# A change to a kernel

A Trainium2 kernel in raw Bass. Each change is traced through the code before it is run; then its result is given, and at the end why.

## The inputs

From the reference program:

~~~python
kernel_name = 'mk_xattn_ffn_d1_seqx_r8_8ed88a'
~~~

The reference program's inputs, by name, type and shape:

~~~text
x: float32 [8, 56, 128]
ctx_1024: float32 [8, 1500, 128]
L0_xattn_Wq: float32 [128, 1024]
L0_xattn_Wkv: float32 [128, 2048]
L0_xattn_Wo: float32 [1024, 128]
L0_xattn_g_in: float32 [128]
L0_xattn_g_out: float32 [128]
L0_xattn_null_kv: float32 [2, 64]
L0_ffn_w_gate: float32 [512, 128]
L0_ffn_w_up: float32 [512, 128]
L0_ffn_w_down: float32 [128, 512]
~~~

## The kernel

This version passes the check below. Parts that the changes do not touch are left out, as marked.

~~~python
from contextlib import ExitStack
import concourse.bass as bass
from concourse import mybir
ALU = mybir.AluOpType
ACT = mybir.ActivationFunctionType
AX = mybir.AxisListType
F32 = mybir.dt.float32
F32R = mybir.dt.float32r
BF16 = mybir.dt.bfloat16
P = 128
B, N, D = 8, 56, 128
M = 1500
H, DH = 16, 64
INNER = H * DH
FF = 512
PAIRS = H // 2
QT = P // H
TILES = N // QT
ROWS = TILES * P
CH, CR = 12, 125
BANK, BANKS = 500, 3
CB = CH // BANKS
NB = 2
GROUPS = B // NB
GR = NB * N
SLOTS = NB * TILES
# ... lines 27 to 30 left out
ROUND = 1.5 * 2.0 ** 23
SCALE = DH ** -0.5
START = [("copy", "wqT0", ("probsT", 0)), ("copy", "wqT1", ("probsT", 1)),
         ("copy", "wkT0", ("probsT", 2)), ("copy", "wkT1", ("probsT", 0)),
         ("copy", "wf0", ("probsT", 1)), ("copy", "wf1", ("probsT", 2)),
         ("copy", "wf2", ("probsT", 0)), ("copy", "wf3", ("probsT", 1)),
         ("split", "ct0", ("scores", 0)), ("split", "ct1", ("scores", 1)), ("split", "ct2", ("scores", 2)),
         ("read", "xT", ("attn", 0)), ("read", "wnk", ("side", 0)),
         ("split", "qk0", ("scores", 0)), ("read", "n0", ("attn", 0)),
         ("split", "qk1", ("scores", 1)), ("read", "n1", ("side", 0)),
# ... lines 41 to 45 left out
FOLD = [(8, 0, "qk0"), (8, 1, "qk1"), (9, 0, "qk2"), (9, 1, "qk3")]
FINISH = [(6, 1, "u0"), (7, 0, "u1"), (7, 1, "o"), (10, 1, "xt"), (11, 0, "gate"), (11, 1, "up"),
          (13, 0, "ht"), (13, 1, "down")]
WEIGHTS = [(3, 1, "wsum"), (5, 0, "wgT"), (6, 0, "wuT"), (7, 0, "wdT"), (7, 1, "nvoT"), (10, 1, "nvo")]
# ... lines 50 to 55 stand in the diff
def steps_at(kind, u, place):
    steps = WEIGHTS if kind == "first" else FINISH
    if kind == "last":
        steps = steps + [x for x in PREP if x[0] < TILES]
    else:
        steps = steps + FOLD + (PREP_FIRST if kind == "first" else PREP)
    return [n for s, p, n in steps if (s, p) == (u, place)]
def steps_of(kind):
    return [n for u in range(SLOTS) for place in (0, 1) for n in steps_at(kind, u, place)]
N_FIRST, N_MIDDLE = len(steps_of("first")), len(steps_of("middle"))
N_SPLIT = len(PREP) + len(FOLD)
class Sides:
    def __init__(self, kind, g):
        self.n = self.split = 0
        self.base = 0 if kind == "first" else N_FIRST + N_MIDDLE * (g - 1)
        self.split_base = N_SPLIT * g
        if kind == "end":
# ... lines 73 to 77 left out
def part_columns(kind, j, second):
    at = P * (TA_LAST if kind == "last" and j == NB - 1 else TA)
    return (at, ROWS) if second else (0, at)
def last_bank_at(v):
    return 2 * (v % AHEAD)
def wait(eng, semaphore, value):
    if isinstance(value, int) and value <= 0:
        return
    eng.wait_ge(semaphore, value)
# ... lines 87 to 90 left out
def build(nc, x, ctx, Wq, Wkv, Wo, g_in, g_out, null_kv, w_gate, w_up, w_down,
          identity, query_of, half_of, head_window, head_of, out):
    with ExitStack() as stack:
# ... lines 94 to 97 left out
        def sem(name):
            return stack.enter_context(nc.semaphore(name))
        scores = psum("scores", [P, BANKS, 512])
        probsT = psum("probsT", [P, CH, P])
# ... lines 102 to 107 stand in the diff
        ctxT_hi = sb("ctxT_hi", [P, 2, M], F32R)
        ctxT_lo = sb("ctxT_lo", [P, 2, M], F32R)
        qk_hi = sb("qk_hi", [P, 2, ROWS], F32R)
        qk_lo = sb("qk_lo", [P, 2, ROWS], F32R)
        qk_next = sb("qk_next", [P, ROWS])
        probs = sb("probs", [P, 2, M + 4])
        pT_hi = sb("pT_hi", [P, CH, ROWS], F32R)
        pT_lo = sb("pT_lo", [P, CH, ROWS], F32R)
        attnT = sb("attnT", [P, NB * ROWS])
        null_probs = sb("null_probs", [P, GROUPS * SLOTS])
        null_sel = sb("null_sel", [P, SLOTS, QT])
# ... lines 119 to 124 left out
        ff_q = sb("ff_q", [P, FF], BF16)
        work = sb("work", [P, 9 * D])
        uT = work[:, 0:PAIRS * GR].rearrange("p (h n) -> p h n", h=PAIRS)
        x2 = work[:, 0:D]
        hqT = work[:, D:3 * D].bitcast(BF16).rearrange("p (k n) -> p k n", n=P)
        yq = work[:, 3 * D:3 * D + D // 2].bitcast(BF16)
        yqT = work[:, 3 * D + D // 2:4 * D].bitcast(BF16)
        hidden = work[0:GR, 4 * D:8 * D]
        z = work[:, 8 * D:9 * D]
        ident = sb("ident", [P, P])
# ... lines 135 to 161 left out
        rstd = sb("rstd", [P, GROUPS])
# ... lines 163 to 170 left out
        wmean = sb("wmean", [P, 3])
# ... lines 172 to 190 left out
        side_filled = sem("side_filled")
        side_drained = sem("side_drained")
        side_rounded = sem("side_rounded")
        side_tanh = sem("side_tanh")
# ... lines 195 to 198 left out
        maxima_found = sem("maxima_found")
        neg_max_ready = sem("neg_max_ready")
        exp_done = sem("exp_done")
# ... lines 202 to 207 stand in the diff
        pT_hi_ready = sem("pT_hi_ready")
        pT_lo_ready = sem("pT_lo_ready")
        attn_ready = sem("attn_ready")
        attn_drained = sem("attn_drained")
# ... lines 212 to 218 left out
        rounding_asked = sem("rounding_asked")
        pool_step = sem("pool_step")
        scales_ready = sem("scales_ready")
        null_sel_ready = sem("null_sel_ready")
        rows_quantised = sem("rows_quantised")
# ... lines 224 to 237 left out
        def _(sp):
            sp.dma_start(xin[0:GR, :, :], x_rows.rearrange("(g p) d -> p g d", p=GR)).then_inc(x_loaded, 16)
            sp.dma_start(ident[:], identity).then_inc(ident_loaded, 16)
            sp.dma_start(wq, Wq).then_inc(wq_loaded, 16)
            sp.dma_start(wk, Wkv[:, 0:INNER]).then_inc(wk_loaded, 16)
            sp.dma_start(raw[0:CR, :, :], ctx_v[0]).then_inc(ctx_loaded, 16)
# ... lines 244 to 250 left out
            def load(batch, transposed, count):
# ... lines 252 to 255 left out
                sp.dma_start(raw[0:CR, :, :], src).then_inc(ctx_loaded, 16)
            def store(group, kind):
                down = Sides(kind, group + 1).base + \
                    (steps_of(kind).index("down") if kind != "end" else len(FINISH) - 1)
                sp.wait_ge(side_drained, down + 1)
# ... lines 261 to 291 left out
        def _(pool):
# ... lines 293 to 296 left out
            def split_low(batch, par):
                pool.wait_ge(ctx_split, 2 * batch + 1)
                pool.tensor_tensor(ctx_lo[0:CR, par, :, :], raw[0:CR, :, :], ctx_hi[0:CR, par, :, :].bitcast(F32),
                                   ALU.subtract).then_inc(ctx_split, 1)
# ... lines 301 to 304 left out
            def normalise(g, u):
                s, par = SLOTS * g + u, u % 2
# ... lines 307 to 309 left out
                pool.tensor_tensor(null_out, probs[:, par, M:M + 1], inv, ALU.mult).then_inc(probs_ready, 1)
                pool.tensor_scalar(probs[:, par, 0:M], probs[:, par, 0:M], inv, 1.0, ALU.mult, ALU.mult
                                   ).then_inc(probs_ready, 1)
# ... lines 313 to 338 left out
            def round_weights(k):
                w = raw_ffn[:, k * FF:(k + 1) * FF]
                pool.wait_ge(scales_found, 1)
                pool.tensor_scalar(w, w, wscale[:, k:k + 1], ROUND, ALU.mult, ALU.add).then_inc(weights_step, 1)
                pool.wait_ge(weights_step, k + 1)
                pool.tensor_scalar(w, w, -ROUND, 1.0, ALU.add, ALU.mult).then_inc(weights_rounded, 1)
            def round_rows(grp):
                pool.wait_ge(rounding_asked, 2 * grp + 1)
                carry()
                pool.tensor_scalar(z[0:GR, :], z[0:GR, :], rstd[0:GR, 0:1], f[0:GR, 3:4], ALU.mult, ALU.mult
                                   ).then_inc(pool_step, 1)
                pool.wait_ge(pool_step, POOL_OPS * grp + 1)
                carry()
                pool.tensor_scalar(z[0:GR, :], z[0:GR, :], ROUND, 1.0, ALU.add, ALU.mult).then_inc(pool_step, 1)
                pool.wait_ge(pool_step, POOL_OPS * grp + 2)
                carry()
                pool.tensor_scalar(yq[0:GR, :], z[0:GR, :], -ROUND, 1.0, ALU.add, ALU.mult
                                   ).then_inc(rows_quantised, 1)
            def scales(grp):
                pool.tensor_scalar(f[0:GR, 4:5], wmean[0:GR, 0:1], f[0:GR, 7:8], 0.5, ALU.mult, ALU.mult
                                   ).then_inc(pool_step, 1)
                pool.wait_ge(pool_step, POOL_OPS * grp + 3)
                carry()
                pool.tensor_scalar(f[0:GR, 5:6], wmean[0:GR, 1:2], f[0:GR, 7:8], f[0:GR, 4:5],
                                   ALU.mult, ALU.mult).then_inc(scales_ready, 1)
            def round_hidden(grp):
                pool.wait_ge(rounding_asked, 2 * grp + 2)
                carry()
                pool.tensor_scalar(hidden, hidden, f[0:GR, 3:4], ROUND, ALU.mult, ALU.add).then_inc(pool_step, 1)
                pool.wait_ge(pool_step, POOL_OPS * grp + 4)
                carry()
                pool.tensor_scalar(ff_q[0:GR, :], hidden, -ROUND, 1.0, ALU.add, ALU.mult
                                   ).then_inc(rows_quantised, 1)
# ... lines 372 to 377 left out
            group("first", 0)
            with pool.Fori(1, GROUPS - 1) as g:
                group("middle", g)
# ... lines 381 to 389 stand in the diff
                s = SLOTS * g + u - 2
                v, b = (u - 2) % TILES, NB * g + (u - 2) // TILES
                act.wait_ge(probsT_ready, s + 1)
# ... lines 393 to 398 stand in the diff
                nc.scalar.copy(pT_hi[0:CR, LATE_C:CH, TA * P:(TA + 1) * P], probsT[0:CR, LATE_C:CH, :]
                               ).then_inc(late_hi_ready, 1)
            def exps(g, u):
                s, par = SLOTS * g + u, u % 2
                act.wait_ge(neg_max_ready, s + 1)
                for k in range(BANKS):
                    n, at = (BANK + 1, last_bank_at(u % TILES)) if k == BANKS - 1 else (BANK, 0)
                    nc.scalar.activation(probs[:, par, k * BANK:k * BANK + n], scores[:, k, at:at + n], ACT.Exp,
                                         bias=neg_max[:, par:par + 1],
                                         accum_out=part_sum[:, par, k:k + 1]).then_inc(exp_done, 1)
            def round_qk(k, bank, rounded):
                e, h = k // 2, HEADS * (k % 2)
# ... lines 411 to 418 stand in the diff
                if name in ("ct0", "ct1", "ct2"):
                    k = int(name[2])
                    nc.scalar.copy(ctxT_hi[:, par, k * BANK:(k + 1) * BANK], side[:, 0:BANK]
                                   ).then_inc(side_rounded, 1)
                elif name[0:2] == "qk":
                    if name == "qk0":
                        act.wait_ge(qk_split, 2 * g + 2)
# ... lines 426 to 432 stand in the diff
                elif name == "gate":
                    act.wait_ge(scales_ready, g)
                    nc.scalar.activation(hidden, side[0:GR, :], ACT.Tanh, scale=f[0:GR, 4:5]).then_inc(side_tanh, 1)
                elif name == "ht":
                    nc.scalar.copy(hqT[:, :, 0:GR], side16[:, 0:FF].rearrange("p (k n) -> p k n", n=P)[:, :, 0:GR]
                                   ).then_inc(side_drained, 1)
                elif name in ("wgT", "wuT", "wdT"):
                    dst = {"wgT": ff_gate, "wuT": ff_up, "wdT": ff_down}[name]
                    nc.scalar.copy(dst[:], side16[:, 0:FF]).then_inc(side_drained, 1)
# ... lines 442 to 446 left out
            def drain_attn(kind, g, u):
                j, v = divmod(u, TILES)
                b = NB * g + j - 1
                second = v == 5
                act.wait_ge(attn_ready, 2 * b + 1 + second)
                base = ROWS * ((j + 1) % 2)
                lo, hi = part_columns(kind if u >= SLOTS else "", (j + 1) % 2, second)
                nc.scalar.copy(attnT[:, base + lo:base + hi], attn[:, 0:hi - lo]).then_inc(attn_drained, 1)
            def group(kind, g):
                sides = Sides(kind, g)
# ... lines 457 to 476 left out
            for n, (lane, name, bank) in enumerate(START):
# ... lines 478 to 481 left out
                if name[0:2] in ("wq", "wk"):
                    dst = wqT if name[1] == "q" else wkT
                    nc.scalar.copy(dst[:, 4 * k:4 * k + 4, :].rearrange("p h d -> p (h d)"), bank_of(bank)
                                   ).then_inc(start_copied, 1)
                elif name[0:2] == "wf":
                    if k == 0:
                        act.wait_ge(ctx_loaded, 16)
                        nc.scalar.copy(ctx_hi[0:CR, 0, :, :], raw[0:CR, :, :]).then_inc(ctx_split, 1)
                    nc.scalar.activation(fold[:, 4 * k:4 * k + 4, :].rearrange("p h d -> p (h d)"), bank_of(bank),
                                         ACT.Copy, scale=SCALE).then_inc(start_copied, 1)
                elif name[0:2] == "ct":
                    nc.scalar.copy(ctxT_hi[:, 0, k * BANK:(k + 1) * BANK], bank_of(bank)[:, 0:BANK]
                                   ).then_inc(start_rounded, 1)
                else:
                    round_qk(k, bank_of(bank), start_rounded)
            group("first", 0)
# ... lines 498 to 510 stand in the diff
                s, par = SLOTS * g + u, u % 2
                dve.wait_ge(scores_ready, 2 * s + 1)
                dve.tensor_reduce(part_max[:, par, 0:1], scores[:, 0:2, 0:BANK], AX.XY, ALU.max
                                  ).then_inc(maxima_found, 1)
            def max_last(g, u):
                s, par = SLOTS * g + u, u % 2
                dve.wait_ge(scores_ready, 2 * s + 2)
                at = last_bank_at(u % TILES)
                dve.tensor_reduce(part_max[:, par, 1:2], scores[:, 2, at:at + BANK + 1], AX.X, ALU.max
                                  ).then_inc(maxima_found, 1)
                dve.wait_ge(maxima_found, 2 * s + 2)
                dve.tensor_reduce(neg_max[:, par:par + 1], part_max[:, par, :], AX.X, ALU.max, negate=True
                                  ).then_inc(neg_max_ready, 1)
            def invert_sums(g, u):
                s, par = SLOTS * g + u, u % 2
                dve.wait_ge(exp_done, BANKS * (s + 1))
                dve.tensor_reduce(row_sum[:, par:par + 1], part_sum[:, par, :], AX.X, ALU.add).then_inc(sum_found, 1)
                dve.wait_ge(sum_found, s + 1)
                dve.reciprocal(inv_sum[:, par:par + 1], row_sum[:, par:par + 1]).then_inc(inv_ready, 1)
            def low_part(g, u):
                s, v = SLOTS * g + u - 2, (u - 2) % TILES
                dve.wait_ge(pT_hi_ready, s + 1)
                c = LATE_C if v == TA else CH
# ... lines 534 to 539 stand in the diff
                dve.tensor_tensor(pT_lo[0:CR, LATE_C:CH, cols], probsT[0:CR, LATE_C:CH, :],
                                  pT_hi[0:CR, LATE_C:CH, cols].bitcast(F32), ALU.subtract).then_inc(late_lo_ready, 1)
            def split_high(batch, par):
                dve.wait_ge(ctx_loaded, 16 * (batch + 1))
                wait(dve, attn_ready, 2 * (batch - 1))
                dve.tensor_copy(ctx_hi[0:CR, par, :, :], raw[0:CR, :, :]).then_inc(ctx_split, 1)
            fin = [0, 0]
            def step(ins):
                fin[1] += 1
                ins.then_inc(finish_step, 1)
            def chain(ins):
                step(ins)
                dve.wait_ge(finish_step, FINISH_OPS * fin[0] + fin[1])
            def moments(src):
                chain(dve.bn_stats(stats[0:GR, 0, :], src))
                dve.memset(f[0:GR, 15:16], 0.0)
                chain(dve.bn_aggr(f[0:GR, 0:2], stats[0:GR, 0, :]))
                dve.tensor_scalar(ve[0:GR, 0:1], f[0:GR, 1:2], EPS, None, ALU.add).then_inc(root_asked, 1)
            def stable_norm(n):
# ... lines 559 to 561 left out
                dve.tensor_scalar(z[0:GR, :], o, f[0:GR, 3:4], None, ALU.mult).then_inc(side_drained, 1)
            def norm_moments(n):
                dve.wait_ge(side_drained, n + 1)
                moments(z[0:GR, :])
            def residual(grp):
                chain(dve.scalar_tensor_tensor(z[0:GR, :], z[0:GR, :], f[0:GR, 0:1], gout[0:GR, :],
                                               ALU.subtract, ALU.mult))
                dve.wait_ge(root_done, 2 + 2 * grp + 1)
                chain(dve.scalar_tensor_tensor(x2[0:GR, :], z[0:GR, :], rstd[0:GR, 0:1], row(xin, grp),
                                               ALU.mult, ALU.add))
                moments(x2[0:GR, :])
            def centre():
                chain(dve.tensor_scalar(z[0:GR, :], x2[0:GR, :], f[0:GR, 0:1], None, ALU.subtract))
                chain(dve.tensor_reduce(f[0:GR, 2:3], z[0:GR, :], AX.X, ALU.max, apply_absolute_value=True))
            def quantise_rows(grp):
                dve.wait_ge(root_done, 2 + 2 * grp + 2)
                chain(dve.tensor_scalar(f[0:GR, 6:7], f[0:GR, 2:3], rstd[0:GR, 0:1], EPS, ALU.mult, ALU.max))
                chain(dve.tensor_scalar(f[0:GR, 7:8], f[0:GR, 6:7], 1.0 / 127.0, None, ALU.mult))
                dve.reciprocal(f[0:GR, 3:4], f[0:GR, 7:8]).then_inc(rounding_asked, 1)
            def hidden_size():
                chain(dve.tensor_reduce(f[0:GR, 2:3], hidden, AX.X, ALU.max, apply_absolute_value=True))
            def quantise_hidden():
# ... lines 584 to 589 stand in the diff
                elif u == 9:
                    centre()
                elif u == 12:
                    quantise_hidden()
# ... lines 594 to 600 left out
            def low_ctxT(k, par, bank, drained):
                cols = slice(k * BANK, (k + 1) * BANK)
                dve.tensor_tensor(ctxT_lo[:, par, cols], bank[:, 0:BANK], ctxT_hi[:, par, cols].bitcast(F32),
                                  ALU.subtract).then_inc(drained, 1)
            def low_qk(k, bank, drained):
                e, h = k // 2, HEADS * (k % 2)
                src = bank[:, 0:HEADS * GR].rearrange("p (h j t i) -> p h j t i", h=HEADS, j=NB, i=QT)
                dve.tensor_tensor(by_head(qk_lo[:, 0, :], e)[:, h:h + HEADS], src[:, :, 0],
                                  by_head(qk_hi[:, 0, :], e)[:, h:h + HEADS].bitcast(F32), ALU.subtract
                                  ).then_inc(drained, 1)
# ... lines 611 to 618 stand in the diff
                    if name[0] == "c":
                        low_ctxT(int(name[2]), par, side, side_drained)
                    else:
                        dve.wait_ge(qk_stashed, 4 * (g + 1) + int(name[2]) + 1)
                        low_qk(int(name[2]), side, side_drained)
                elif name == "wsum":
                    dve.wait_ge(side_filled, n + 1)
                    dve.tensor_scalar(wmean[:], side[:, 0:3], 1.0 / (FF * D), EPS, ALU.mult, ALU.max
                                      ).then_inc(side_drained, 1)
                    dve.wait_ge(side_drained, n + 1)
                    dve.reciprocal(wscale[:], wmean[:]).then_inc(scales_found, 1)
                elif name in ("nvoT", "nvo"):
                    dve.wait_ge(side_filled, n + 1)
                    dve.tensor_copy(nvo[:], side[:, 0:D]).then_inc(side_drained, 1)
                elif name == "u0":
                    dve.wait_ge(probs_ready, 2 * SLOTS * g)
                    cols = null_probs[:, SLOTS * grp:SLOTS * g] if isinstance(grp, int) else \
                        null_probs[:, bass.ds(grp * SLOTS, SLOTS)]
                    dve.tensor_tensor(null_sel[:], cols.unsqueeze(2).broadcast_to((P, SLOTS, QT)),
                                      sel[:].unsqueeze(1).broadcast_to((P, SLOTS, QT)), ALU.mult
                                      ).then_inc(null_sel_ready, 1)
                elif name == "o":
                    fin[0], fin[1] = grp, 0
                    dve.wait_ge(side_filled, n + 1)
                    stable_norm(n)
                elif name == "gate":
                    dve.wait_ge(side_tanh, grp + 1)
                    dve.scalar_tensor_tensor(hidden, hidden, 1.0, side[0:GR, :], ALU.add, ALU.mult
# ... lines 647 to 653 stand in the diff
                    dve.wait_ge(side_filled, n + 1)
                    wait(dve, out_written, 16 * grp)
                    dve.wait_ge(finish_step, FINISH_OPS * grp + fin[1])
                    dve.scalar_tensor_tensor(result[0:GR, :], side[0:GR, 0:D], f[0:GR, 8:9], x2[0:GR, :],
                                             ALU.mult, ALU.add).then_inc(side_drained, 1)
            def clip_weights(k):
                dve.wait_ge(weights_rounded, k + 1)
                if k > 0:
                    dve.wait_ge(side_filled, steps_of("first").index(("wgT", "wuT")[k - 1]) + 1)
                dve.tensor_scalar(ff_q[:], raw_ffn[:, k * FF:(k + 1) * FF], 1.0, -1.0, ALU.min, ALU.max
                                  ).then_inc(weights_quantised, 1)
            def group(kind, g):
                sides = Sides(kind, g)
                o_step = sides.base + (steps_of(kind).index("o") if kind != "first" else 0)
                for u in range(SLOTS):
                    j, v = divmod(u, TILES)
# ... lines 670 to 675 left out
                    if "up" in steps_at(kind, u, 1):
                        side_step("up", sides, g, (j + 1) % 2)
                    if kind != "first" or u >= 2:
                        low_part(g, u)
                    for name in steps_at(kind, u, 1):
                        if name in SPLIT:
                            side_step(name, sides, g, (j + 1) % 2)
# ... lines 683 to 687 left out
                    if v == TILES - 1 and not (kind == "last" and j == NB - 1):
                        split_high(NB * g + j + 1, (j + 1) % 2)
                    for name in steps_at(kind, u, 1):
                        if name not in SPLIT and name != "up":
                            side_step(name, sides, g, (j + 1) % 2)
                    if kind != "first":
# ... lines 694 to 699 stand in the diff
                    steps[0] += 1
                    ins.then_inc(start_step, 1)
                dve.wait_ge(start_step, steps[0])
            def start_moments(src):
                start_chain([dve.bn_stats(stats[0:GR, k, :], src[0:GR, k, :]) for k in range(GROUPS)])
                start_chain([dve.bn_aggr(mv[0:GR, k, :], stats[0:GR, k, :]) for k in range(GROUPS)])
                dve.tensor_scalar(ve[0:GR, :], mv[0:GR, :, 1], EPS, None, ALU.add).then_inc(root_asked, 1)
# ... lines 707 to 709 left out
            start_chain([dve.tensor_scalar(xw[:, k, :], xin[0:GR, k, :], mv[0:GR, k, 0:1], rstd[0:GR, k:k + 1],
                                           ALU.subtract, ALU.mult) for k in range(GROUPS)])
            start_chain([dve.tensor_reduce(mxs[0:GR, :], xw, AX.X, ALU.max)])
            start_chain([dve.reciprocal(ve[0:GR, :], mxs[0:GR, :])])
            start_chain([dve.tensor_scalar(xw[:, k, :], xw[:, k, :], ve[0:GR, k:k + 1], None, ALU.mult)
# ... lines 715 to 717 left out
            dve.tensor_copy(ident16[:], ident[:]).then_inc(xn_ready, 1)
            dve.wait_ge(small_loaded, SMALL)
            dve.tensor_scalar(halves[:], halves[:], null_k[:, 0:1], None, ALU.mult).then_inc(xn_ready, 1)
            dve.wait_ge(root_done, 2)
            for k in range(GROUPS):
                dve.tensor_scalar(xw[:, k, :], xw[:, k, :], mv[0:GR, k, 0:1], rstd[0:GR, k:k + 1],
                                  ALU.subtract, ALU.mult).then_inc(xn_ready, 1)
            names = [name for _, name, _ in START]
            for n in map(names.index, VECTOR_ORDER):
                lane, name, bank = START[n]
# ... lines 728 to 730 left out
                if name == "wnk":
                    dve.tensor_scalar(wnk, src[:, 0:H], SCALE, None, ALU.mult).then_inc(start_read, 1)
# ... lines 733 to 737 left out
                elif name == "n1":
                    slots = GROUPS * SLOTS
                    dve.tensor_tensor(null_rows, src[:, 0:GROUPS * GR].rearrange("p (s i) -> p s i", i=QT),
                                      sel[:].unsqueeze(1).broadcast_to((P, slots, QT)), ALU.mult
                                      ).then_inc(start_read, 1)
                    dve.wait_ge(start_read, 4)
                    dve.tensor_reduce(null_scores[:], null_rows, AX.X, ALU.add).then_inc(start_read, 1)
# ... lines 745 to 750 left out
                        dve.wait_ge(qk_stashed, k + 1)
                        low_qk(k, src, start_split)
            group("first", 0)
# ... lines 754 to 761 stand in the diff
                    norm_moments(sides.base + sides.n - 1)
# ... lines 763 to 773 stand in the diff
                nc.tensor.matmul(out_ap, high, m_high, start=start, stop=False)
                nc.tensor.matmul(out_ap, high, m_low, start=False, stop=False)
                return nc.tensor.matmul(out_ap, low, m_high, start=False, stop=stop)
            def score_banks(g, u, banks, prepared_at):
                j, v = divmod(u, TILES)
                s, par = SLOTS * g + u, j % 2
                if v == 0:
                    wait(pe, side_drained, prepared_at - (j == 0 and 0 in banks))
                    if j == 1 and 0 in banks:
                        pe.wait_ge(qk_split, 2 * g + 2)
                cols = slice(v * P, (v + 1) * P)
                for k in banks:
                    wait(pe, exp_done, BANKS * (s - 1) + k + 1)
                    keys = slice(k * BANK, (k + 1) * BANK)
                    at = last_bank_at(v) if k == BANKS - 1 else 0
                    if k == BANKS - 1 and at == 0:
                        n = min(AHEAD, TILES - v)
                        nc.tensor.matmul(scores[:, k, BANK:BANK + 2 * n - 1:2], ident[:],
# ... lines 792 to 796 left out
            def transpose_probs(g, u):
                s, par = SLOTS * g + u - 2, u % 2
                j, v = divmod(u, TILES)
                pe.wait_ge(probs_ready, 2 * (s + 1))
                wait(pe, pT_lo_ready, s)
                for c in range(CH):
                    if c == LATE_C and v == TA + 3:
                        pe.wait_ge(late_lo_ready, NB * g + j + 1)
                    last = nc.tensor.transpose(probsT[0:CR, c, :], probs[:, par, c * CR:(c + 1) * CR], ident[:])
                last.then_inc(probsT_ready, 1)
            def probs_by_ctx(kind, g, u):
                j, v = divmod(u, TILES)
                if v == TILES - 1:
                    b, jb, first, part, parts = NB * g + j, j, True, 0, 3
                elif v < 2:
                    b, jb, first, part, parts = NB * g + j - 1, j - 1, True, v + 1, 3
                else:
                    b, jb, first, part, parts = NB * g + j - 1, j - 1, False, v - 2, 4
                par = jb % 2
                lo, hi = part_columns(kind if u >= SLOTS - 1 else "", jb % 2, not first)
                tiles = hi // P
                if part == 0:
                    pe.wait_ge(pT_lo_ready, SLOTS * g + TILES * (j - (not first)) + tiles)
                    wait(pe, attn_drained, 2 * b + (not first))
                    pe.wait_ge(ctx_split, 2 * (b + 1))
                per = CH // parts
                for c in range(part * per, (part + 1) * per):
                    pairs = ((ctx_hi, pT_hi), (ctx_lo, pT_hi), (ctx_hi, pT_lo))
                    for i, (w, m) in enumerate(pairs):
                        last = nc.tensor.matmul(attn[:, 0:hi - lo], w[0:CR, par, c, :], m[0:CR, c, lo:hi],
# ... lines 827 to 832 stand in the diff
                                               ident[0:CR, 0:CR])
                return last
            def fold_queries(k, rows, bank):
# ... lines 836 to 844 stand in the diff
                elif name[0:2] == "qk":
                    at = GR * (g + 1)
                    last = fold_queries(int(name[2]), xnT[:, at:at + GR] if isinstance(at, int) else
                                        xnT[:, bass.ds(at, GR)], side)
                elif name in ("u0", "u1"):
                    k = int(name[1])
                    if k == 0:
                        pe.wait_ge(attn_drained, 2 * NB * g)
# ... lines 853 to 859 stand in the diff
                    pe.wait_ge(null_sel_ready, g)
                    nc.tensor.matmul(side[0:GR, 0:D], null_sel[:].rearrange("p s i -> p (s i)"), nvo[:],
                                     start=True, stop=False)
                    for h in range(PAIRS):
                        last = nc.tensor.matmul(side[0:GR, 0:D], uT[:, h, :], wo[:, h, :],
                                                start=False, stop=(h == PAIRS - 1))
                elif name == "xt":
                    pe.wait_ge(rows_quantised, 2 * g - 1)
# ... lines 868 to 874 stand in the diff
                        last = nc.tensor.transpose(side16[:, k * P:k * P + GR], ff_q[0:GR, k * P:(k + 1) * P],
                                                   ident16[0:GR, 0:GR])
                elif name == "down":
                    for k in range(FF // P):
                        last = nc.tensor.matmul(side[0:GR, 0:D], hqT[:, k, 0:GR], ff_down[:, k * P:(k + 1) * P],
                                                start=(k == 0), stop=(k == FF // P - 1))
                elif name == "wsum":
                    pe.wait_ge(weights_summed, 3)
                    last = nc.tensor.matmul(side[:, 0:3], ones[:], wabs[:], start=True, stop=True)
                elif name in ("wgT", "wuT", "wdT"):
                    pe.wait_ge(weights_quantised, 1 + ("wgT", "wuT", "wdT").index(name))
                    for k in range(FF // P):
                        last = nc.tensor.transpose(side16[:, k * P:(k + 1) * P], ff_q[:, k * P:(k + 1) * P],
                                                   ident16[:])
                elif name == "nvoT":
                    pe.wait_ge(window_set, 1)
                    for h in range(PAIRS):
                        last = nc.tensor.matmul(side[:, 0:P], wo[:, h, :],
# ... lines 893 to 897 left out
            def group(kind, g):
                sides = Sides(kind, g)
# ... lines 900 to 918 left out
            for n, (lane, name, bank) in enumerate(START):
                done, banks = {"copy": (start_copied, 3), "read": (start_read, 2), "split": (start_split, 3)}[lane]
                wait(pe, done, lanes[lane] - banks + 1)
# ... lines 922 to 948 left out
                elif name == "xT":
                    pe.wait_ge(xn_ready, 2 + GROUPS)
                    for i in range(GROUPS):
                        last = nc.tensor.transpose(out_bank[:, i * GR:(i + 1) * GR], xw[:, i, :],
                                                   ident[0:GR, 0:GR])
# ... lines 954 to 965 left out
            pe.wait_ge(start_split, 7)
            pe.wait_ge(start_read, 5)
            group("first", 0)
# ... lines 969 to 981 stand in the diff
    import numpy as _np
    import concourse.bacc as _bacc
    from concourse import mybir as _mybir
# ... lines 985 to 989 left out
    arrays["query_of"] = (((r % DH) // PAIRS)[:, None] == _np.arange(QT)[None, :]).astype(_np.float32)
    window = _np.zeros((P, 2, QT, 15), _np.float32)
    window[0:DH, 0, :, PAIRS - 1] = 1.0
    window[DH:P, 1, :, PAIRS - 1] = 1.0
    arrays["half_of"] = (r[:, None] // DH == _np.arange(2)[None, :]).astype(_np.float32)
    arrays["head_window"] = window.reshape(P, 16, 15)
    arrays["head_of"] = (_np.arange(H)[:, None] == (2 * (r % PAIRS) + r // DH)[None, :]).astype(_np.float32)
# ... lines 997 to 1002 left out
~~~

## The check

Each version is built for the chip and then run in the instruction-level simulator with its race detector on. The run must end, and the outputs must be finite and agree with the reference within bounds. A version can fail by a data race, a semaphore race, a deadlock, NaN or inf, wrong values, a read of memory that it has not written, or a refusal by the build. The simulator fills memory that was never written with NaN and refuses most reads of bytes that still belong to an earlier tile.

## Change 1, to the kernel above

~~~diff
--- before.py
+++ after.py
@@ -50,6 +50,7 @@
 PREP_FIRST = [(0, 1, "ct0"), (1, 0, "ct1"), (1, 1, "ct2")] + PREP[3:]
 SPLIT = ("qk0", "qk1", "qk2", "qk3", "ct0", "ct1", "ct2")
 EARLY = ("ct0", "ct1", "ct2", "qk0", "qk1", "qk2", "qk3", "xt")
+APART = ("u1", "up")
 HEADS = 4
 POOL_OPS = 4
 FINISH_OPS = 15
@@ -102,6 +103,8 @@
         attn = psum("attn", [P, 512])
         side = psum("side", [P, 512])
         side16 = side[:].bitcast(BF16)
+        def side_bank(kind, name):
+            return probsT[:, 0:4, :].rearrange("p c n -> p (c n)") if kind == "end" and name in APART else side[:]
         raw = sb("raw", [P, CH, D])
         ctx_hi = sb("ctx_hi", [P, 2, CH, D], F32R)
         ctx_lo = sb("ctx_lo", [P, 2, CH, D], F32R)
@@ -202,6 +205,9 @@
         sum_found = sem("sum_found")
         inv_ready = sem("inv_ready")
         probs_ready = sem("probs_ready")
+        end_transposed = sem("end_transposed")
+        end_hi_ready = sem("end_hi_ready")
+        end_lo_ready = sem("end_lo_ready")
         late_hi_ready = sem("late_hi_ready")
         late_lo_ready = sem("late_lo_ready")
         probsT_ready = sem("probsT_ready")
@@ -381,9 +387,6 @@
             group("last", GROUPS - 1)
             root(1, 2 + 2 * (GROUPS - 1) + 1)
             root(1, 2 + 2 * (GROUPS - 1) + 2)
-            round_rows(GROUPS - 1)
-            scales(GROUPS - 1)
-            round_hidden(GROUPS - 1)
         @block.scalar
         def _(act):
             def high_part(g, u):
@@ -393,6 +396,12 @@
                 wait(act, attn_ready, 2 * (b - 1) + (1 if v <= TA else 2))
                 c = LATE_C if v == TA else CH
                 nc.scalar.copy(pT_hi[0:CR, 0:c, v * P:(v + 1) * P], probsT[0:CR, 0:c, :]).then_inc(pT_hi_ready, 1)
+            def end_high(i):
+                cols = slice((TILES - 2 + i) * P, (TILES - 1 + i) * P)
+                for k in range(BANKS):
+                    act.wait_ge(end_transposed, BANKS * i + k + 1)
+                    c = slice(k * CB, (k + 1) * CB)
+                    nc.scalar.copy(pT_hi[0:CR, c, cols], probsT[0:CR, c, :]).then_inc(end_hi_ready, 1)
             def late_high(g, u):
                 b = NB * g + (u - 2) // TILES
                 wait(act, attn_ready, 2 * (b - 1) + 2)
@@ -411,8 +420,9 @@
                 src = bank[:, 0:HEADS * GR].rearrange("p (h j t i) -> p h j t i", h=HEADS, j=NB, i=QT)
                 nc.scalar.copy(by_head(qk_next[:], e)[:, h:h + HEADS], src[:, :, 1]).then_inc(qk_stashed, 1)
                 nc.scalar.copy(by_head(qk_hi[:, 0, :], e)[:, h:h + HEADS], src[:, :, 0]).then_inc(rounded, 1)
-            def side_step(name, sides, g, par):
+            def side_step(name, sides, g, par, kind=""):
                 n, r = sides.take(name)
+                bank = side_bank(kind, name)
                 if name in ("o", "wsum", "nvoT", "nvo", "up", "down"):
                     return
                 act.wait_ge(side_filled, n + 1)
@@ -426,7 +436,7 @@
                     round_qk(int(name[2]), side, side_rounded)
                 elif name in ("u0", "u1"):
                     k = int(name[1])
-                    nc.scalar.copy(uT[:, 4 * k:4 * k + 4, :], side[:, 0:4 * GR].rearrange("p (h n) -> p h n", h=4)
+                    nc.scalar.copy(uT[:, 4 * k:4 * k + 4, :], bank[:, 0:4 * GR].rearrange("p (h n) -> p h n", h=4)
                                    ).then_inc(side_drained, 1)
                 elif name == "xt":
                     nc.scalar.copy(yqT[:, 0:GR], side16[:, 0:GR]).then_inc(side_drained, 1)
@@ -498,13 +508,14 @@
             with act.Fori(1, GROUPS - 1) as g:
                 group("middle", g)
             group("last", GROUPS - 1)
-            for u in (SLOTS, SLOTS + 1):
-                high_part(GROUPS - 1, u)
+            act.wait_ge(attn_ready, 2 * (B - 1))
+            for i in range(2):
+                end_high(i)
             drain_attn("last", GROUPS - 1, SLOTS + 1)
             drain_attn("last", GROUPS - 1, SLOTS + 5)
             sides = Sides("end", GROUPS)
             for _, _, name in FINISH:
-                side_step(name, sides, GROUPS, 0)
+                side_step(name, sides, GROUPS, 0, "end")
         @block.vector
         def _(dve):
             def max_banks(g, u):
@@ -534,6 +545,13 @@
                 cols = slice(v * P, (v + 1) * P)
                 dve.tensor_tensor(pT_lo[0:CR, 0:c, cols], probsT[0:CR, 0:c, :], pT_hi[0:CR, 0:c, cols].bitcast(F32),
                                   ALU.subtract).then_inc(pT_lo_ready, 1)
+            def end_low(i):
+                cols = slice((TILES - 2 + i) * P, (TILES - 1 + i) * P)
+                for k in range(BANKS):
+                    dve.wait_ge(end_hi_ready, BANKS * i + k + 1)
+                    c = slice(k * CB, (k + 1) * CB)
+                    dve.tensor_tensor(pT_lo[0:CR, c, cols], probsT[0:CR, c, :], pT_hi[0:CR, c, cols].bitcast(F32),
+                                      ALU.subtract).then_inc(end_lo_ready, 1)
             def late_low(g, u):
                 dve.wait_ge(late_hi_ready, NB * g + (u - 2) // TILES + 1)
                 cols = slice(TA * P, (TA + 1) * P)
@@ -584,6 +602,18 @@
                 chain(dve.tensor_scalar(f[0:GR, 7:8], f[0:GR, 2:3], EPS, 1.0 / 127.0, ALU.max, ALU.mult))
                 dve.reciprocal(f[0:GR, 3:4], f[0:GR, 7:8]).then_inc(rounding_asked, 1)
                 step(dve.tensor_scalar(f[0:GR, 8:9], wmean[0:GR, 2:3], f[0:GR, 7:8], None, ALU.mult))
+            def end_round_rows():
+                dve.wait_ge(rounding_asked, 2 * GROUPS - 1)
+                chain(dve.tensor_scalar(z[0:GR, :], z[0:GR, :], rstd[0:GR, 0:1], f[0:GR, 3:4], ALU.mult, ALU.mult))
+                chain(dve.tensor_scalar(z[0:GR, :], z[0:GR, :], ROUND, None, ALU.add))
+                dve.tensor_scalar(yq[0:GR, :], z[0:GR, :], ROUND, None, ALU.subtract).then_inc(rows_quantised, 1)
+                chain(dve.tensor_scalar(f[0:GR, 4:5], wmean[0:GR, 0:1], f[0:GR, 7:8], 0.5, ALU.mult, ALU.mult))
+                dve.tensor_scalar(f[0:GR, 5:6], wmean[0:GR, 1:2], f[0:GR, 7:8], f[0:GR, 4:5],
+                                  ALU.mult, ALU.mult).then_inc(scales_ready, 1)
+            def end_round_hidden():
+                dve.wait_ge(rounding_asked, 2 * GROUPS)
+                chain(dve.tensor_scalar(hidden, hidden, f[0:GR, 3:4], ROUND, ALU.mult, ALU.add))
+                dve.tensor_scalar(ff_q[0:GR, :], hidden, ROUND, None, ALU.subtract).then_inc(rows_quantised, 1)
             def finish_between(u, grp, o_step):
                 if u == 8:
                     norm_moments(o_step)
@@ -611,8 +641,9 @@
             def split_high_qk(g):
                 dve.wait_ge(qk_stashed, 4 * (g + 1))
                 dve.tensor_copy(qk_hi[:, 1, :], qk_next[:]).then_inc(qk_split, 1)
-            def side_step(name, sides, g, par):
+            def side_step(name, sides, g, par, kind=""):
                 n, r = sides.take(name)
+                bank = side_bank(kind, name)
                 grp = g - 1
                 if name in SPLIT:
                     dve.wait_ge(side_rounded, r + 1)
@@ -647,7 +678,7 @@
                                              ).then_inc(side_drained, 1)
                 elif name == "up":
                     dve.wait_ge(side_filled, n + 1)
-                    dve.scalar_tensor_tensor(hidden, hidden, f[0:GR, 5:6], side[0:GR, :], ALU.mult, ALU.mult
+                    dve.scalar_tensor_tensor(hidden, hidden, f[0:GR, 5:6], bank[0:GR, :], ALU.mult, ALU.mult
                                              ).then_inc(side_drained, 1)
                     dve.wait_ge(side_drained, n + 1)
                 elif name == "down":
@@ -694,6 +725,7 @@
                         finish_after(u, g - 1)
                     elif u in (4, 5, 6):
                         clip_weights(u - 4)
+                assert kind == "first" or fin[1] == FINISH_OPS, fin[1]
             steps = [0]
             def start_chain(instructions):
                 for ins in instructions:
@@ -754,8 +786,8 @@
             with dve.Fori(1, GROUPS - 1) as g:
                 group("middle", g)
             group("last", GROUPS - 1)
-            for u in (SLOTS, SLOTS + 1):
-                low_part(GROUPS - 1, u)
+            for i in range(2):
+                end_low(i)
             sides = Sides("end", GROUPS)
             for _, _, name in FINISH:
                 if name == "xt":
@@ -763,11 +795,12 @@
                     residual(GROUPS - 1)
                     centre()
                     quantise_rows(GROUPS - 1)
+                    end_round_rows()
                 if name == "ht":
                     hidden_size()
                     quantise_hidden()
-                side_step(name, sides, GROUPS, 0)
-            assert fin[1] == FINISH_OPS, fin[1]
+                    end_round_hidden()
+                side_step(name, sides, GROUPS, 0, "end")
         @block.tensor
         def _(pe):
             def three_passes(out_ap, high, low, m_high, m_low, start, stop):
@@ -827,6 +860,31 @@
                                                 start=(c == 0 and i == 0), stop=(c == CH - 1 and i == 2))
                 if part == parts - 1:
                     last.then_inc(attn_ready, 1)
+            def end_transposes(i):
+                s = GROUPS * SLOTS - 2 + i
+                pe.wait_ge(probs_ready, 2 * (s + 1))
+                if i == 0:
+                    pe.wait_ge(pT_lo_ready, s)
+                for c in range(CH):
+                    if i > 0 and c % CB == 0:
+                        pe.wait_ge(end_lo_ready, c // CB + 1)
+                    last = nc.tensor.transpose(probsT[0:CR, c, :], probs[:, s % 2, c * CR:(c + 1) * CR], ident[:])
+                    if c % CB == CB - 1:
+                        last.then_inc(end_transposed, 1)
+            def end_probs_by_ctx():
+                lo, hi = part_columns("last", NB - 1, True)
+                par = (B - 1) % 2
+                pe.wait_ge(attn_drained, 2 * B - 1)
+                pe.wait_ge(end_hi_ready, 2 * BANKS)
+                for c in range(CH):
+                    for w in (ctx_hi, ctx_lo):
+                        nc.tensor.matmul(attn[:, 0:hi - lo], w[0:CR, par, c, :], pT_hi[0:CR, c, lo:hi],
+                                         start=(c == 0 and w is ctx_hi), stop=False)
+                pe.wait_ge(end_lo_ready, 2 * BANKS)
+                for c in range(CH):
+                    last = nc.tensor.matmul(attn[:, 0:hi - lo], ctx_hi[0:CR, par, c, :], pT_lo[0:CR, c, lo:hi],
+                                            start=False, stop=(c == CH - 1))
+                last.then_inc(attn_ready, 1)
             def transpose_ctx(k, bank):
                 for i in range(CB):
                     last = nc.tensor.transpose(bank[:, i * CR:(i + 1) * CR], raw[0:CR, CB * k + i, :],
@@ -836,9 +894,11 @@
                 for i in range(HEADS):
                     last = nc.tensor.matmul(bank[:, i * GR:(i + 1) * GR], fold[:, HEADS * k + i, :], rows, start=True, stop=True)
                 return last
-            def side_step(name, sides, g, j):
+            def side_step(name, sides, g, j, kind=""):
                 n, _ = sides.take(name)
-                wait(pe, side_drained, n)
+                bank = side_bank(kind, name)
+                if kind != "end" or name not in APART:
+                    wait(pe, side_drained, n)
                 if name in ("ct0", "ct1", "ct2"):
                     pe.wait_ge(ctx_loaded, 16 * (NB * g + j + 2))
                     last = transpose_ctx(int(name[2]), side)
@@ -853,7 +913,7 @@
                     for h in range(4 * k, 4 * k + 4):
                         for e in range(2):
                             last = nc.tensor.matmul(
-                                side[e * DH:(e + 1) * DH, (h % 4) * GR:(h % 4 + 1) * GR],
+                                bank[e * DH:(e + 1) * DH, (h % 4) * GR:(h % 4 + 1) * GR],
                                 wv[:, h * P + e * DH:h * P + (e + 1) * DH], attn_by_head[:, :, e, :, h],
                                 start=True, stop=True)
                 elif name == "o":
@@ -868,7 +928,7 @@
                     last = nc.tensor.transpose(side16[:, 0:GR], yq[0:GR, :], ident16[0:GR, 0:GR])
                 elif name in ("gate", "up"):
                     w = ff_gate if name == "gate" else ff_up
-                    last = nc.tensor.matmul(side[0:GR, :], yqT[:, 0:GR], w[:], start=True, stop=True)
+                    last = nc.tensor.matmul(bank[0:GR, :], yqT[:, 0:GR], w[:], start=True, stop=True)
                 elif name == "ht":
                     pe.wait_ge(rows_quantised, 2 * g)
                     for k in range(FF // P):
@@ -969,13 +1029,13 @@
             with pe.Fori(1, GROUPS - 1) as g:
                 group("middle", g)
             group("last", GROUPS - 1)
-            for u in range(SLOTS, SLOTS + TILES - 1):
-                if u < SLOTS + 2:
-                    transpose_probs(GROUPS - 1, u)
-                probs_by_ctx("last", GROUPS - 1, u)
+            for i in range(2):
+                end_transposes(i)
+                probs_by_ctx("last", GROUPS - 1, SLOTS + i)
+            end_probs_by_ctx()
             sides = Sides("end", GROUPS)
             for _, _, name in FINISH:
-                side_step(name, sides, GROUPS, 0)
+                side_step(name, sides, GROUPS, 0, "end")
 _INS = ["x", "ctx_1024", "L0_xattn_Wq", "L0_xattn_Wkv", "L0_xattn_Wo", "L0_xattn_g_in", "L0_xattn_g_out",
         "L0_xattn_null_kv", "L0_ffn_w_gate", "L0_ffn_w_up", "L0_ffn_w_down"]
 def kernel(**inputs):
~~~

### Trace

1. The diff in order.
 - `APART = ("u1", "up")`, `side_bank`: in kind "end", these two steps use `probsT[:, 0:4, :]` as one 512-column view instead of `side`.
 - Three new semaphores: `end_transposed`, `end_hi_ready`, `end_lo_ready`.
 - Pool loses `round_rows`, `scales`, `round_hidden` for the last group.
 - ACT: `end_high` replaces two `high_part` calls; `side_step` takes `kind` and reads `bank` for u0/u1.
 - DVE: `end_low`, `end_round_rows`, `end_round_hidden`; `up` reads `bank`; the `FINISH_OPS` assert moves into `group`.
 - PE: `end_transposes`, `end_probs_by_ctx`; `side_step` skips `wait(pe, side_drained, n)` for the APART names at the end.

2. Constants: TILES = 7, SLOTS = 14, GROUPS = 4, GR = 112, CB = 4, total slots 56. One probsT chunk is 128 fp32 = 512 B, so chunks 4k..4k+3 make exactly one 2 KiB bank. The view of chunks 0..3 is bank 0 of probsT, and `c n` is contiguous. A matmul of 512 fp32 columns fits it. PSUM is unchanged at 3 + 3 + 1 + 1 = 8 banks.

3. End transposes, i = 0: s = 54. PE waits `probs_ready` ≥ 110 and `pT_lo_ready` ≥ 54. Slots 0..53 have had `low_part` by the end of group "last", giving exactly 54, so probsT is free. Each fourth chunk increments `end_transposed`: 1, 2, 3. ACT waits 1, 2, 3 and increments `end_hi_ready` 1, 2, 3; DVE waits those and increments `end_lo_ready` 1, 2, 3. For i = 1 PE waits `probs_ready` ≥ 112, then at c = 0, 4, 8 `end_lo_ready` ≥ 1, 2, 3. Could ACT still be reading that bank? DVE's increment k follows ACT's copy k, so both readers are done. ACT then waits 4, 5, 6. No bank is shared between engines at once.

4. Does `end_high` overwrite pT_hi that an earlier batch still needs? Columns are tiles 5 and 6 (640..895). `act.wait_ge(attn_ready, 2 * (B - 1))` is 14, meaning both halves of batch 6 are done. The replaced `high_part` had v = 5, 6, which asks 2 * 6 + 2 = 14 for v > TA. DVE's pT_lo writes follow `end_hi_ready`, so they inherit this.

5. Attn: `probs_by_ctx("last", 3, 14)` and u = 15 are parts 1 and 2 of batch 7, ending with `attn_ready` = 15. `drain_attn` at SLOTS + 1 waits 15 and makes `attn_drained` 15 = 2B − 1, on which `end_probs_by_ctx` waits. ACT reaches that drain only after `end_high(1)`, which needs the transposes PE issues earlier, so there is no cycle. The hi passes wait `end_hi_ready` ≥ 6 and the lo pass `end_lo_ready` ≥ 6. Tiles up to 4 are covered by `pT_lo_ready` ≥ 54. Start is only at c = 0 with ctx_hi, stop at c = 11; `attn_ready` becomes 16, which the second drain wants.

6. u1 into probsT bank 0 without waiting for u0: are the last readers done? PE itself passed `end_lo_ready` ≥ 6 before this point in its queue, and that implies ACT and DVE have finished with the bank. It writes 4 * GR = 448 columns, and ACT reads 448. The step `o` keeps `wait(pe, side_drained, n)`, which counts u0 and u1, both by ACT. Therefore `up`, later, cannot overwrite u1's bank before the drain. That closes the bank reuse.

7. Pool work moved to DVE. `end_round_rows` waits `rounding_asked` ≥ 7, the increment of `quantise_rows(3)`; z steps go through `chain`; yq increments `rows_quantised` to 7 = 2g − 1 for g = 4, what PE's `xt` asks. f[4:5] is chained before f[5:6] reads it. `scales_ready` reaches 4, awaited by ACT's gate with g = 4. DVE's later read of f[5:6] is behind `side_tanh`, which is behind `scales_ready`. `end_round_hidden` waits `rounding_asked` ≥ 8 and makes `rows_quantised` 8 for `ht`. All operands are SBUF tiles on VectorE, which is legal.

8. The assert: fin[1] resets at `o`, and every non-first group must contribute 15 for the thresholds `FINISH_OPS * fin[0] + fin[1]` to work. At the end, the extra chain calls raise fin[1] beyond 15, but fin[0] = 3 is the last group, so no later threshold is shifted. `down` waits the new fin[1], which is reached.

9. `up` without its PE wait. Yqt is safe: gate, ahead of it on PE, waits for xt's drain. But which other ordering did `wait(pe, side_drained, n)` carry for `up`? With n equal to the number of steps before it, it meant that gate had been drained, by
 `dve.scalar_tensor_tensor(hidden, hidden, 1.0, side[0:GR, :], ALU.add, ALU.mult ... ).then_inc(side_drained, 1)`.
 That instruction writes `hidden`. The next DVE step is
 `dve.wait_ge(side_filled, n + 1)` then `dve.scalar_tensor_tensor(hidden, hidden, f[0:GR, 5:6], bank[0:GR, :], ...)`,
 which reads `hidden` and writes it again.

10. Before the change, the chain was: gate's DVE completion → `side_drained` → PE up → `side_filled` → DVE up. In the end path PE issues up's matmul directly after gate's, with no wait; `side_filled` can reach n + 1 before DVE has even begun gate. Is anything else between the two DVE instructions? The end loop adds code only before "xt" and "ht"; `sides.take` and `side_bank` emit nothing; the gate and up branches adjoin with no wait after gate's increment. ACT's tanh precedes gate and so gives nothing for gate's own output.

11. Does queue order on VectorE close it? The Trainium skill's VectorE page says the pipeline drain does not make a same-engine read-after-write safe: a following instruction without a semaphore can read stale data. The code agrees elsewhere: `wsum` waits its own `side_drained` before reading wmean, `up` itself is followed by `dve.wait_ge(side_drained, n + 1)`, and `chain` waits after each producer. Here 112 × 512 of `hidden` is written and immediately read with nothing ordering the pair. This is a data race in SBUF, on the end path only; middle and last groups keep the PE wait.

12. Remaining places: `ht` keeps its wait, which covers up's drain, and `hidden_size` follows up's own wait on `side_drained`. Nothing else opens.

13. Weighing: the PSUM reuse, the split transposes and the moved rounding all close. The one fault is the gate → up dependency on `hidden`, formerly carried through PE's dropped `side_drained` wait. It is present on every schedule as an unordered pair, so the race detector should report it before any value comparison. The remaining doubt is whether the detector counts two VectorE instructions in queue order as unordered. The forecast is a data race.

Verdict before the run: it fails with a data race (chance of passing: 10 in 100).

### Result

The version failed with a data race.

~~~text
RaceCondition: Single-core race (core 0)
READ(work) without proper synchronization with prior op WRITE(work) which is DVE instruction #548, but this READ is only synchronized with DVE instructions through #547.
Prior Instruction I-2154 : DVE TensorScalarPtr wait:S[side_tanh]>=4 out=[dt.float32@work_set+512:[[1152, 112], [1, 512]]] in=[dt.float32@work_set+512:[[1152, 112], [1, 512]], 1, dt.float32@side_set:[[512, 112], [1, 512]]] op0=AluOpType.add reverse0=False op1=AluOpType.mult reverse1=False apply_transpose=False is_tensor_scalar_addr=False is_scalar_tensor_tensor=True is_tensor_tensor_scan=False negate_second_output=False  update:S[side_drained]++1
Current Instruction I-2156 : DVE TensorScalarPtr wait:S[side_filled]>=69 out=[dt.float32@work_set+512:[[1152, 112], [1, 512]]] in=[dt.float32@work_set+512:[[1152, 112], [1, 512]], dt.float32@f_set+5:[[16, 112], [1, 1]], dt.float32@probsT_set:[[1536, 112], [1, 512]]] op0=AluOpType.mult reverse0=False op1=AluOpType.mult reverse1=False apply_transpose=False is_tensor_scalar_addr=False is_scalar_tensor_tensor=True is_tensor_tensor_scan=False negate_second_output=False  update:S[side_drained]++1
~~~

## Trying a fix

Steps 9 to 11 found it. I-2154 is gate's write of `hidden` (`work_set+512`), DVE #548. I-2156 is `up`, reading it and `probsT_set` after `side_filled` ≥ 69. With n = 68, only the dropped PE wait had tied it to gate's `side_drained` increment, hence #547.

~~~diff
--- before.py
+++ after.py
@@ -678,4 +678,6 @@
                                              ).then_inc(side_drained, 1)
                 elif name == "up":
+                    if kind == "end":
+                        dve.wait_ge(side_drained, n)
                     dve.wait_ge(side_filled, n + 1)
                     dve.scalar_tensor_tensor(hidden, hidden, f[0:GR, 5:6], bank[0:GR, :], ALU.mult, ALU.mult
~~~

For `up` n is 68, which counts every earlier step, gate last, so `side_drained` ≥ 68 proves gate's write done. The only later increment is `up`'s own, ordered after the wait. Gate's drain needs nothing from `up`, so no cycle arises, and PE still runs ahead into probsT. The wait adds no increment. The remaining risk is a fault later in the end path, in the moved hidden rounding or `down`, whose counts agree on recounting. Chance of passing: 90 in 100.

The patched version passed the check.

The patch cures the fault: `dve.wait_ge(side_drained, n)` orders gate's write before `up`'s read in kind "end", and PE's early `up` matmul into probsT stays. It gives up no part of the change. The pass bears out the order in the simulator; the patched version was not run on a chip. The forecast's "The only later increment is `up`'s own" is false: `ht` and `down` increment `side_drained` too, both ordered after `up`'s increment.

## Why change 1 failed

The deciding rule is the race detector's: two VectorE instructions in queue order are not ordered for a read of what the first one wrote. The Trainium skill's VectorE page agrees. Before the change, PE's own wait protected these lines.

Harm on a chip is unclear: the page's stale cases read a scalar statistic or a tile's tail at once, whereas this read starts 511 columns before the last one written; not run.

The trace in hindsight. Steps 9 to 11 decided it, and they hold. The recounts hold: 54 low parts, `attn_ready` 14, 15 and 16, `rows_quantised` 7 and 8. Step 4's "for v > TA" and step 5's cover of tiles up to 4 rest on `TA`, `TA_LAST` and `LATE_C`, whose values are not printed; step 5 also leaves `late_lo_ready` unmentioned. The result settles step 13's doubt: the detector does count two DVE instructions in queue order as unordered. The patched version adds only one wait and passes, so no second fault showed.

To carry over. When a change removes one engine's wait so that it can run ahead into a spare bank, check whether that wait also carried an order between two instructions of another engine, such as a DVE write of a tile and the next DVE read of it.
